# A change to a kernel

A Trainium2 kernel in raw Bass. Each change is traced through the code before it is run; then its result is given, and at the end why.

## The inputs

From the reference program:

~~~python
kernel_name = 'mk_sandwich_d2_jaxref_r4_773f9b'
~~~

The reference program's inputs, by name, type and shape:

~~~text
L0_attn_hidden_states: float32 [4, 512, 512]
L0_attn_in_proj_w: float32 [1024, 512]
L0_attn_gate_proj_w: float32 [1024, 512]
L0_attn_out_proj_w: float32 [512, 1024]
L0_attn_conv_weight: float32 [1024, 4]
L0_attn_conv_bias: float32 [1024]
L0_attn_dt_w: float32 [16, 64]
L0_attn_dt_b: float32 [16]
L0_attn_A_log: float32 [16, 64]
L0_attn_B: float32 [16, 64]
L0_attn_C: float32 [16, 64]
L0_attn_D: float32 [16, 64]
L0_ffn_gate_weight: float32 [8, 512]
L0_ffn_gate_up_weights: float32 [8, 704, 512]
L0_ffn_down_weights: float32 [8, 512, 352]
L0_ffn_shared_gate_up: float32 [1408, 512]
L0_ffn_shared_down: float32 [512, 704]
L1_attn_Wq: float32 [512, 2048]
L1_attn_Wk: float32 [512, 2048]
L1_attn_Wv: float32 [512, 2048]
L1_attn_Wa: float32 [512, 16]
L1_attn_ba: float32 [16]
L1_attn_Wb: float32 [512, 16]
L1_attn_bb: float32 [16]
L1_attn_Wg: float32 [512, 2048]
L1_attn_Wo: float32 [2048, 512]
L1_attn_qcw: float32 [2048, 4]
L1_attn_qcb: float32 [2048]
L1_attn_kcw: float32 [2048, 4]
L1_attn_kcb: float32 [2048]
L1_attn_vcw: float32 [2048, 4]
L1_attn_vcb: float32 [2048]
L1_attn_ln_w: float32 [128]
L1_attn_ln_b: float32 [128]
L1_ffn_switch_w: float32 [8, 262144]
L1_ffn_switch_b: float32 [8]
L1_ffn_w1: float32 [8, 32, 32]
L1_ffn_b1: float32 [8, 32]
L1_ffn_w2: float32 [8, 32, 32]
L1_ffn_b2: float32 [8, 32]
L1_ffn_w3: float32 [512, 512]
L1_ffn_b3: float32 [512]
~~~

## The kernel

This version passes the check below. Parts that the changes do not touch are left out, as marked.

~~~python
from contextlib import ExitStack
import concourse.bass as bass
from concourse import mybir
from concourse.alu_op_type import AluOpType as ALU
ACT = mybir.ActivationFunctionType
AX = mybir.AxisListType
F32 = mybir.dt.float32
U32 = mybir.dt.uint32
I32 = mybir.dt.int32
P = 128
DM = 512
KD = DM // P
NB = 4
SEQ = 512
TPB = SEQ // P
# ... lines 16 to 18 left out
CT = INNER // P
TAPS = 4
NE = 8
FE = 352
FT = [(0, 128), (128, 128), (256, 96)]
NSH = 2
NX = NE + NSH
# ... lines 26 to 36 left out
GATED = len(FT) - 1
UNGATED = [f for f in range(NSH * len(FT)) if f != GATED]
KEPT = [NB - 2, NB - 1]
AHEAD = 5
class Program:
    def __init__(self, nc, io):
        self.nc, self.io = nc, io
        self.lasting = ExitStack()
# ... lines 45 to 49 left out
    def swdge_sem(self, name):
        return self.lasting.enter_context(self.nc.semaphore(name))
# ... lines 52 to 59 left out
    def sb(self, stack, name, shape, dt=F32):
        return stack.enter_context(self.nc.sbuf_tensor(name, shape, dt))
    def ps(self, stack, name, shape, dt=F32):
        return stack.enter_context(self.nc.psum_tensor(name, shape, dt))
def stand(e, passed):
    e.sem_inc(passed, 1)
# ... lines 66 to 74 left out
def rstd_vector(e, ve, t, g, var, step, n):
# ... lines 76 to 80 left out
    for i in range(3):
        e.wait_ge(step, n + 4 * i + 3)
        e.tensor_tensor(t, g, g, ALU.mult).then_inc(step, 1)
        e.wait_ge(step, n + 4 * i + 4)
        e.tensor_tensor(t, t, ve, ALU.mult).then_inc(step, 1)
        e.wait_ge(step, n + 4 * i + 5)
# ... lines 87 to 93 stand in the diff
    T1 = TAPS - 1
    RS = 15
    with ExitStack() as st:
        sb = lambda n, s: pr.sb(st, "a_" + n, s)
        ps = lambda n, s: pr.ps(st, "a_ps_" + n, s)
# ... lines 99 to 113 left out
        drive = sb("drive", [P, 2, SEQ])
        skip = sb("skip", [P, 2, SEQ])
        state = sb("state", [P, 2, SEQ])
        y = sb("y", [P, TPB, DM])
# ... lines 118 to 126 stand in the diff
        first_loaded, second_loaded, out_loaded = sem("first_weights_loaded"), sem("second_weights_loaded"), sem("out_weights_loaded")
        cols_loaded, shared_loaded = sem("columns_loaded"), sem("shared_loaded")
        head_mask, dt_made, exp_made, neg_made = sem("head_mask"), sem("dt_made"), sem("exp_made"), sem("neg_made")
        pj_ready, gt_ready, dt_ready, yo_ready = sem("pj_ready"), sem("gt_ready"), sem("dt_ready"), sem("yo_ready")
        tap_done = sem("tap_done")
        conv_step = sem("conv_step")
        gt_free = sem("gt_free")
        silu_done = sem("silu_done")
        soft_step = sem("soft_step")
        pos_done = sem("pos_done")
# ... lines 137 to 152 left out
        def _(e):
# ... lines 154 to 163 left out
            e.dma_start(s_gu0[:, :, 0:2 * FE], io["w_gu"][NE]).then_inc(shared_loaded, 16)
            e.dma_start(s_gu0[:, :, 2 * FE:2 * FE + NE], io["gate_w"]).then_inc(shared_loaded, 16)
# ... lines 166 to 176 left out
            e.wait_ge(shared_loaded, 16 * 2)
        @block.gpsimd
        def _(e):
# ... lines 180 to 196 left out
            for m in range(NB * CT):
                c = m % CT
                e.wait_ge(silu_done, m + 1)
# ... lines 200 to 203 left out
        def _(e):
            def turn_tile(i, c):
                j = i * TPB + c
                e.wait_ge(x_normed, j + 1)
                if j > 0:
                    e.wait_ge(xt_done, j)
                for k in range(KD):
                    mm = e.transpose(turned[:, k, :], yn[:, c, k * P:(k + 1) * P], con["ident"][:, :])
                mm.then_inc(turn_ready, 1)
            def turn(i):
                for c in range(TPB):
                    turn_tile(i, c)
            def project_in(m):
                b, c = m // CT, m % CT
                if m >= 2:
                    e.wait_ge(conv_step, (m - 1) * T1)
                for k in range(KD):
                    mm = e.matmul(pj[c % 2][:, :], w_in[:, k, c * P:(c + 1) * P], XT[:, b, k, :],
                                  start=(k == 0), stop=(k == KD - 1))
                mm.then_inc(pj_ready, 1)
            def project_gate(m):
# ... lines 225 to 227 left out
                for k in range(KD):
                    mm = e.matmul(gt[:, :], w_gate[:, k, c * P:(c + 1) * P], XT[:, b, k, :],
                                  start=(k == 0), stop=(k == KD - 1))
                mm.then_inc(gt_ready, 1)
            def step_size(m):
                c = m % CT
                e.wait_ge(silu_done, m + 1)
                if m >= 2:
                    e.wait_ge(pos_done, m - 1)
                e.matmul(dtp[c % 2][:, :], dt_mat[:, c, :], xc[:, c, :], start=True, stop=True).then_inc(dt_ready, 1)
            def out(b, t, lo, hi):
                if lo == 0 and b * TPB + t >= 2:
                    e.wait_ge(y_free, b * TPB + t - 1)
                for c in range(lo, hi):
# ... lines 242 to 248 left out
            turn(0)
# ... lines 250 to 254 left out
            for h in range(NH2):
# ... lines 256 to 262 left out
                if h in (1, 2):
                    project_in(m)
                    step_size(m - 1)
                    turn_tile(h, 1)
                    project_gate(m)
                    turn_tile(h, 2)
                    project_in(m + 1)
                    turn_tile(h, 3)
# ... lines 271 to 281 left out
                if b < 0:
                    turn_tile(h + 1, 0)
                    step_size(m + 2)
                else:
                    between = (lambda c: turn_tile(turned_in[h], c)) if h in turned_in else (lambda c: None)
# ... lines 287 to 289 left out
                    out(b, t, CT // 2, CT)
                    between(1)
                    step_size(m + 3)
                    out(b, t + 1, 0, CT // 2)
# ... lines 294 to 302 stand in the diff
            out(NB - 1, 3, 0, CT // 2)
# ... lines 304 to 310 stand in the diff
                            (dt_w, "dt_w"), (col_b, "col_b"), (col_c, "col_c"), (col_d, "col_d")):
                e.dma_start(t[:], io[name]).then_inc(cols_loaded, 16)
            def turn_tile(i, c):
                e.wait_ge(turn_ready, i * TPB + c + 1)
                e.activation(XT[:, i % NB, :, c * P:(c + 1) * P], turned[:, :, :], ACT.Copy).then_inc(xt_done, 1)
            def turn(i):
                for c in range(TPB):
                    turn_tile(i, c)
            def first(m):
                b, c = m // CT, m % CT
                e.wait_ge(pj_ready, m + 1)
                if m >= 2:
                    e.wait_ge(silu_done, m - 1)
                e.activation(conv[:, c % 2, :], pj[c % 2][:, :], ACT.Identity, bias=conv_b[:, c:c + 1],
# ... lines 325 to 329 left out
            def silu(m):
                c = m % CT
                e.wait_ge(conv_step, (m + 1) * T1)
# ... lines 333 to 335 left out
                e.activation(xc[:, c, :], conv[:, c % 2, :], ACT.Silu).then_inc(silu_done, 1)
            def step_size(m):
                c = m % CT
                z, s = dtp[c % 2][:, :], soft[:, c % 2, :]
# ... lines 340 to 343 left out
                e.activation(pos[:, c % 2, :], z, ACT.Relu, bias=dt_b[:, c:c + 1]).then_inc(pos_done, 1)
# ... lines 345 to 354 left out
            def take_y(b, t):
# ... lines 356 to 358 left out
                e.activation(y[:, t, :], yo[t % 2][:, :], ACT.Copy, scale=0.5).then_inc(y_free, 1)
            e.wait_ge(cols_loaded, 16 * 8)
            e.activation(exp_a[:, :], a_log[:, :], ACT.Exp).then_inc(exp_made, 1)
            turn(0)
            turned_in = {0: 1, 1: 2, 2: 3, 5: NB, 7: NB + 1}
            for h in range(NH2):
# ... lines 365 to 375 left out
                between = (lambda c: turn_tile(turned_in[h], c)) if h in turned_in else (lambda c: None)
# ... lines 377 to 424 left out
        def _(e):
# ... lines 426 to 469 left out
            def taps(m):
                c = m % CT
                e.wait_ge(tap_done, m + 1)
                for s in range(1, TAPS):
                    if s > 1:
                        e.wait_ge(conv_step, m * T1 + s - 1)
                    o = conv[:, c % 2, s:SEQ]
                    e.scalar_tensor_tensor(o, pj[c % 2][:, 0:SEQ - s], conv_w[:, c, TAPS - 1 - s:TAPS - s], o,
                                           ALU.mult, ALU.add).then_inc(conv_step, 1)
            def size(m):
                i = m % 2
                e.wait_ge(soft_step, 3 * m + 3)
                e.wait_ge(pos_done, m + 1)
# ... lines 483 to 485 left out
            def driven(m):
                c, i = m % CT, m % 2
                e.wait_ge(dt_done, m + 1)
                e.wait_ge(silu_done, m + 1)
# ... lines 490 to 622 left out
class KeptShared:
    def __init__(self, XT, s_gu0):
        tiles = XT[:, :, :, :].rearrange("p b k s -> p (b k) s")
        self.w_dn = tiles[:, NB * KD - NSH * len(FT):, :].rearrange("p (i f) d -> p i f d", i=NSH)
        gated = s_gu0[:, :, :].rearrange("p k f -> p (k f)")[:, 0:len(KEPT) * SEQ]
        self.gated = gated.rearrange("p (b s) -> p b s", b=len(KEPT))
        self.acts = tiles
    def act(self, b, f):
        j = KEPT.index(b)
        if f == GATED:
            return self.gated[:, j, :]
        return self.acts[:, j * len(UNGATED) + UNGATED.index(f), :]
class ExpertRows:
    def __init__(self, pr, stack):
# ... lines 637 to 643 stand in the diff
        sb = lambda n, s, dt=F32: pr.sb(st, "b_" + n, s, dt)
        ps = lambda n, s: pr.ps(st, "b_ps_" + n, s)
        sem = lambda n: pr.sem("b_" + n)
        shape = [P, NT, NE]
        t = route_tiles(sb, NT)
        s_gu1, s_dn = sb("s_gu1", [P, KD, 2 * FE]), sb("s_dn", [P, NSH, len(FT), DM])
        hs = [sb(f"hs{i}", [P, SEQ]) for i in range(2)]
        act = sb("act", [P, NF + NB - 1, SEQ])
        gate_rows = sb("gate_rows", [NE, NB, SEQ])
# ... lines 653 to 659 left out
        tile_i, tile_f = sb("tile_i", [P, 2, NT], I32), sb("tile_f", [P, 2, NT])
        at = sb("at", [P, 2, NT], U32)
        tile_no, passed, expert_f = sb("tile_no", [P, NS]), sb("passed", [P, NS, NE - 1]), sb("expert_f", [P, NS])
# ... lines 663 to 671 stand in the diff
        rows_copied = sem("rows_copied")
        GW = FT[GATED][1]
        others = UNGATED
        tiles_of = [(b, GATED) for b in range(NB)] + [(b, f) for b in range(NB) for f in others]
        of_batch = lambda b, lo=0, hi=NF - 1: range(NB + (NF - 1) * b + lo, NB + (NF - 1) * b + hi)
        slot = lambda b, f: NF + b - 1 if f == GATED and b > 0 else f
        prefer_made, routing_made = sem("prefer_made"), sem("routing_made")
        logits_ready, counts_ready = sem("logits_ready"), sem("counts_ready")
        route = sem("route")
# ... lines 681 to 686 left out
        g_ready, u_ready = sem("g_ready"), sem("u_ready")
        silu_done = sem("silu_done")
        act_done = sem("act_done")
        y_ready = sem("y_ready")
        y_copied = sem("y_copied")
        y_stored = [sem("y_stored0"), sem("y_stored1")]
# ... lines 693 to 695 left out
        def _(e):
            e.dma_start(s_gu1[:, :, :], io["w_gu"][NE + 1]).then_inc(s_gu_loaded, 16)
# ... lines 698 to 701 left out
            for x in range(NE):
                e.dma_start(w_gu[:, x], io["w_gu"][x]).then_inc(gu_loaded, 16)
            for b in range(NB - len(KEPT)):
                for c in range(TPB):
                    e.wait_ge(y_copied, b * TPB + c + TPB + 1)
                    e.dma_start(rows(io["y_shared"], b)[:, c, :], y[c % 2][:, :]).then_inc(y_stored[c % 2], 16)
            for s in y_stored:
                e.wait_ge(s, 16 * (NT - TPB * len(KEPT)) // 2 + 16)
# ... lines 710 to 716 stand in the diff
                e.memset(t["prefer"][:, x:x + 1], float(NE - x)).then_inc(prefer_made, 1)
            e.memset(first_of_expert[:, :, :], 1.0).then_inc(prefer_made, 1)
            e.wait_ge(prefer_made, NE + 1)
# ... lines 720 to 735 left out
            e.dma_start(rt.token[:, :], io["slot_token"].rearrange("(p t) o -> p (t o)", p=P)).then_inc(token_loaded, 16)
            pr.clear_retired(e)
            e.wait_ge(token_loaded, 16)
            for i in range(2):
                e.tensor_copy(rows_in.one_token[i][:, :], rt.token[:, i:i + 1]).then_inc(first_copied, 1)
            for i in range(2):
                e.wait_ge(first_copied, i + 1)
                e.indirect_dma_start(rows_in.x[i][:, :], None, io["xn"].rearrange("b s d -> (b s) d"),
                                     bass.IndirectOffsetOnAxis(rows_in.one_token[i][:, :], 0)).then_inc(rows_in.loaded[i], 16)
        @block.tensor
        def _(e):
            def gate_logits(b):
                e.wait_ge(rows_copied, b + 1)
                for c in range(TPB):
                    mm = e.transpose(logits[:, b * TPB + c, :], gate_rows[:, b, c * P:(c + 1) * P], con["ident"][0:NE, 0:NE])
                if b == NB - 1:
                    mm.then_inc(logits_ready, 1)
            def counts():
                e.wait_ge(chosen, 1)
                for dst, mask in ((earlier, "before"), (in_tile, "ones")):
                    mm = e.matmul(dst, con[mask][:, :], t["key"][:, :, :], start=True, stop=True)
                mm.then_inc(counts_ready, 1)
            def up(s):
# ... lines 759 to 771 stand in the diff
                i, width = f // len(FT), FT[f % len(FT)][1]
                return e.matmul(y_ps[c][:, :], act[0:width, slot(b, f), c * P:(c + 1) * P], s_dn[0:width, i, f % len(FT), :],
                                start=(f == GATED), stop=(f == NF - 1))
            def downs(b):
                acts_before = 2 + of_batch(b)[-1]
                e.wait_ge(act_done, acts_before)
                for c in range(TPB):
                    e.wait_ge(y_copied, TPB * b + c + 1)
                    for f in [GATED] + others[:-1]:
                        down(b, c, f)
# ... lines 782 to 788 stand in the diff
            e.wait_ge(s_gu_loaded, 16)
            for s in of_batch(0, 2, 4):
                up(s)
            counts()
            for s in of_batch(0, 4):
                up(s)
            e.wait_ge(s_dn_loaded, 16 * NSH)
# ... lines 796 to 802 left out
        @block.scalar
        def _(e):
            def silus(of):
                for s in of:
# ... lines 807 to 816 stand in the diff
                    e.wait_ge(y_stored[c % 2], 16 * (TPB // 2 * b + c // 2) + 16)
                    e.activation(y[c % 2][:, :], y_ps[c][:, :], ACT.Copy).then_inc(y_copied, 1)
            e.preload_act_table_set("silu_and_others")
            silus(range(NB + 2))
# ... lines 821 to 831 left out
        def _(e):
            def acts(of):
                for s in of:
                    b, f = tiles_of[s]
                    width = FT[f % len(FT)][1]
                    if f == 0 and b > 0 and b not in KEPT:
                        e.wait_ge(y_ready, TPB * b + TPB)
# ... lines 839 to 845 stand in the diff
            m = softmax_front(e, logits, t, shape, route, 1)
            m = softmax_back(e, t, shape, route, m + 1)
            m = top2(e, t["score"][:, :, :], shape, t, route, m)
            e.wait_ge(route, m)
            e.tensor_tensor(t["key"][:, :, :], t["one1"][:, :, :], t["one2"][:, :, :], ALU.add).then_inc(chosen, 1)
            def of_choice(dst, table, m):
                for k, one in enumerate(("one1", "one2")):
# ... lines 853 to 855 left out
                    e.tensor_reduce(dst[:, k, :], t["rest"][:, :, :], AX.X, ALU.add).then_inc(route, 1)
                    m += 2
                return m
            m = of_choice(rt.weight, t["score"][:, :, :], m)
# ... lines 860 to 885 left out
            e.tensor_copy(rt.slot[:, :, :], slot_f[:, :, :]).then_inc(route, 1)
            e.tensor_scalar(at_f[:, :, :], slot_f[:, :, :], float(NS), None, ALU.mult).then_inc(route, 1)
            e.wait_ge(route, m + 2)
            e.tensor_scalar(tile_i[:, :, :], rt.slot[:, :, :].bitcast(I32), P.bit_length() - 1, None, ALU.arith_shift_right).then_inc(route, 1)
# ... lines 890 to 902 left out
            e.tensor_copy(rt.expert[:, :], expert_f[0:1, :]).then_inc(route, 1)
            for b in range(1, NB):
                if b == NB - 1:
                    acts(of_batch(b, 0, NF - 2))
                    for k in KEPT:
                        e.tensor_copy(kept.act(k, GATED)[0:GW, :], act[0:GW, slot(k, GATED), :]).then_inc(gated_kept, 1)
# ... lines 909 to 911 left out
def phase_moe_experts(pr, con, w_gu, gu_loaded, rt, rows_in, kept):
    nc, io = pr.nc, pr.io
    NF = len(FT)
    with ExitStack() as st:
        sb = lambda n, s, dt=F32: pr.sb(st, "x_" + n, s, dt)
        ps = lambda n, s: pr.ps(st, "x_ps_" + n, s)
# ... lines 918 to 922 left out
        hs, act, actT = two(sb, "hs", [P, FE]), two(sb, "act", [P, FE]), two(sb, "actT", [P, NF, P])
        y = two(sb, "y", [P, DM])
        g_ps, u_ps = two(ps, "g", [P, SEQ]), two(ps, "u", [P, SEQ])
        xt_ps, at_ps = ps("xt", [P, KD, P]), ps("at", [P, KD, P])
        y_ps = two(ps, "y", [P, DM])
# ... lines 928 to 932 left out
        silu_done = sem("silu_done")
        act_done = sem("act_done")
        at_ready, at_done = sem("at_ready"), sem("at_done")
        y_ready = sem("y_ready")
        y_copied = sem("y_copied")
        y_stored = [sem("y_stored0"), sem("y_stored1")]
# ... lines 939 to 948 left out
        def _(e):
            for i in range(NE):
                e.dma_start(w_dn[:, i], io["w_dn"][i]).then_inc(dn_loaded, 16)
            def store(t, par, half):
                e.wait_ge(y_copied, t + 3)
                stand(e, pr.waits_passed)
                e.dma_start(io["y_slots"][t], y[par][:, :]).then_inc(y_stored[par], 16)
            for i in range(NSH):
                e.dma_start(kept.w_dn[:, i], io["w_dn"][NE + i]).then_inc(kept_loaded, 16)
# ... lines 958 to 962 left out
        def _(e):
            for s, k in ((xt_ready, 2), (act_done, 2), (y_copied, 2), (y_stored[0], 16), (y_stored[1], 16)):
                e.sem_inc(s, k)
            def gather(t, par, half):
                e.wait_ge(xt_ready, t + 1)
                stand(e, pr.waits_passed)
                e.tensor_copy(one_token[par][:, :], rt.token[:, bass.ds(t, 1)]).then_inc(copied, 1)
# ... lines 970 to 977 left out
        def _(e):
# ... lines 979 to 983 left out
            def down(t, par):
# ... lines 985 to 987 left out
                e.wait_ge(y_copied, t + 1)
# ... lines 989 to 991 left out
                mm.then_inc(y_ready, 1)
            def tile(t, par, half):
                expert = e.value_load(rt.expert[0:1, bass.ds(t, 1)], min_val=0, max_val=NE - 1)
                e.wait_ge(xt_done, t + 1)
                e.wait_ge(act_done, t + 1)
# ... lines 997 to 1004 left out
                e.wait_ge(act_done, t + 3)
# ... lines 1006 to 1008 left out
            e.wait_ge(gu_loaded, 16 * NE)
# ... lines 1010 to 1013 left out
        def _(e):
            e.preload_act_table_set("silu_and_others")
            def copy_xT(t, par):
                e.wait_ge(xt_ready, t + 3)
                e.activation(xT[par][:, :, :], xt_ps[:, :, :], ACT.Copy).then_inc(xt_done, 1)
            def copy_y(t, par, half):
                e.wait_ge(y_ready, t + 1)
                e.wait_ge(y_stored[par], 16 * half + 16)
                e.activation(y[par][:, :], y_ps[par][:, :], ACT.Copy).then_inc(y_copied, 1)
            def tile(t, par, half):
                e.wait_ge(gu_ready, t + 1)
                e.activation(hs[par][:, :], g_ps[par][:, 0:FE], ACT.Silu).then_inc(silu_done, 1)
# ... lines 1026 to 1033 left out
        def _(e):
            def tile(t, par, half):
                e.wait_ge(gu_ready, t + 1)
                e.wait_ge(silu_done, t + 1)
                e.tensor_tensor(act[par][:, :], hs[par][:, :], u_ps[par][:, 0:FE], ALU.mult).then_inc(act_done, 1)
                e.wait_ge(at_ready, t + 1)
                for f0, n, width in ((0, NF - 1, P), (NF - 1, 1, FT[-1][1])):
                    e.tensor_copy(actT[par][0:width, f0:f0 + n, :], at_ps[0:width, f0:f0 + n, :]).then_inc(at_done, 1)
# ... lines 1042 to 1060 left out
def phase_moe_out(pr, con, XT, rt, tab, first, kept):
    nc, io = pr.nc, pr.io
    T1 = TAPS - 1
    UNITS = 3 * HG
    PJ = 3
    STAGES = 4
    with ExitStack() as st:
# ... lines 1068 to 1089 left out
        pj = [pr.ps(st, f"o_ps_pj{i}", [P, SEQ]) for i in range(PJ)]
        shared_loaded, x_loaded = [sem(f"shared_loaded{i}") for i in range(2)], [sem(f"x_loaded{i}") for i in range(2)]
# ... lines 1092 to 1102 left out
        middle_made, cum_copied, rows_ready, rows_copied, rows_stored = sem("middle_made"), sem("cum_copied"), sem("rows_ready"), sem("rows_copied"), sem("rows_stored")
        pj_ready, tap_done, conv_step, silu_done = sem("pj_ready"), sem("tap_done"), sem("conv_step"), sem("silu_done")
# ... lines 1105 to 1113 left out
        def _(e):
            def load(b):
                e.dma_start(shared[b % 2][:, :, :], rows(io["y_shared"], b)).then_inc(shared_loaded[b % 2], 16)
# ... lines 1117 to 1125 left out
            for b in range(NB):
# ... lines 1127 to 1129 left out
                e.dma_start(io["xt_d"][b], XT[:, b, :, :]).then_inc(xt_stored, 16)
# ... lines 1131 to 1151 left out
            e.wait_ge(rows_copied, 1)
# ... lines 1153 to 1160 left out
        def _(e):
            for b in range(NB):
                if b >= 2:
                    e.wait_ge(y_done, TPB * (b - 1))
                for c in range(TPB):
                    for k in range(2):
                        n = b * TPB + c
                        e.indirect_dma_start(picked[b % 2][k][:, c, :], None, io["y_slots"].rearrange("t p d -> (t p) d"),
                                             bass.IndirectOffsetOnAxis(rt.slot[:, k, n:n + 1], 0)).then_inc(picked_loaded[b % 2][c], 16)
# ... lines 1170 to 1180 left out
        def _(e):
            def down(i):
# ... lines 1183 to 1186 left out
                for f in order:
                    width = FT[f % len(FT)][1]
# ... lines 1189 to 1191 left out
            def turn(b):
                for c in range(TPB):
                    j = b * TPB + c
                    e.wait_ge(x_normed, j + 1)
                    if j >= 2:
                        e.wait_ge(xt_done, j - 1)
                    for k in range(KD):
                        mm = e.transpose(turned[c % 2][:, k, :], xn[:, c, k * P:(k + 1) * P], con["ident"][:, :])
                    mm.then_inc(turn_ready, 1)
            def gate_logits(b):
                e.wait_ge(ab_loaded, 32)
                e.wait_ge(xt_done, TPB * (b + 1))
                if b == 1:
                    e.wait_ge(z0_done, 1)
                for c in range(TPB):
                    for k in range(KD):
                        mm = e.matmul(z_ps[:, b * TPB + c, :], XT[:, b, k, c * P:(c + 1) * P], w_ab[:, k, :],
                                      start=(k == 0), stop=(k == KD - 1))
                mm.then_inc(z_ready, 1)
            def unit(u):
# ... lines 1212 to 1216 left out
                if u >= PJ:
                    e.wait_ge(conv_step, T1 * (u - PJ + 1))
# ... lines 1219 to 1259 left out
        def _(e):
            def scale(b, src, dst, mv_ready, mv, ln, rs, nb, ln_done, rstd, offset, normed):
# ... lines 1262 to 1267 left out
                for c in range(TPB):
                    e.activation(dst[:, c, :], src[:, c, :], ACT.Identity, bias=nb[:, c:c + 1], scale=rs[:, c:c + 1]).then_inc(normed, 1)
# ... lines 1270 to 1277 left out
            def take_turned(b):
                for c in range(TPB):
                    e.wait_ge(turn_ready, b * TPB + c + 1)
                    e.activation(XT[:, b, :, c * P:(c + 1) * P], turned[c % 2][:, :, :], ACT.Copy).then_inc(xt_done, 1)
# ... lines 1282 to 1288 left out
            def silu(u):
                e.wait_ge(conv_step, T1 * (u + 1))
                e.activation(dest(u), dest(u), ACT.Silu).then_inc(silu_done, 1)
            def take_down(i):
# ... lines 1293 to 1296 left out
                e.activation(first.conv[:, i % STAGES, :], pj[i % PJ][:, :], ACT.Copy).then_inc(down_copied, 1)
# ... lines 1298 to 1315 left out
            for b in range(1, NB):
# ... lines 1317 to 1326 left out
                if b == 2:
                    e.wait_ge(cum0_ready, 1)
                    e.activation(cum0, cum_ps[0][:, 0:TPB * HG], ACT.Copy).then_inc(cum0_copied, 1)
# ... lines 1330 to 1332 left out
                if b == 2:
                    e.wait_ge(row0_ready, 1)
                    e.activation(row0, cum_ps[2][0:TPB * HG, 0:P], ACT.Copy).then_inc(row0_copied, 1)
# ... lines 1336 to 1345 left out
            e.activation(cum.rearrange("p i m -> p (i m)"), cum_ps[0], ACT.Copy).then_inc(cum_copied, 1)
# ... lines 1347 to 1350 left out
            e.activation(cum_rows[:, :, :], turned[0][:, 0:2, :], ACT.Copy).then_inc(rows_copied, 1)
        @block.vector
        def _(e):
# ... lines 1354 to 1363 left out
            def sums(b):
                i = b % 2
                weight = lambda k, c: rt.weight[:, k, b * TPB + c:b * TPB + c + 1]
                e.wait_ge(shared_loaded[i], 16 * (b // 2 + 1))
# ... lines 1368 to 1382 left out
            def taps(u):
                m, h = u // HG, u % HG
                e.wait_ge(tap_done, u + 1)
                for s in range(1, TAPS):
                    if s > 1:
                        e.wait_ge(conv_step, T1 * u + s - 1)
                    o = dest(u)[:, s:SEQ]
                    e.scalar_tensor_tensor(o, pj[u % PJ][:, 0:SEQ - s], first.conv_t[0][:, m, h, TAPS - 1 - s:TAPS - s], o,
                                           ALU.mult, ALU.add).then_inc(conv_step, 1)
# ... lines 1392 to 1433 left out
            taps(UNITS - 1)
            e.wait_ge(logs_done, 2 * NG)
            e.wait_ge(cum_copied, 1)
# ... lines 1437 to 1448 stand in the diff
           ("gain", "decay_before", "decay_upto", "decay_all")}
    tab["not_yet"] = pr.sb(stack, "c_not_yet", [P, P])
    tab["G"] = pr.sb(stack, "c_G", [P, TPB, HG, P])
    tab["xs1"] = pr.sb(stack, "c_xs1", [P, KD, SEQ])
    return tab
def phase_delta(pr, con, XT, tab, given):
# ... lines 1455 to 1468 left out
    with ExitStack() as st:
        sb = lambda n, s: pr.sb(st, "c_" + n, s)
        ps = lambda n, s: pr.ps(st, "c_ps_" + n, s)
        sem = lambda n: pr.sem("c_" + n)
        w, conv_t = given.w, given.conv_t
        in_XT = [XT[:, b, :, :].rearrange("p c (h m) -> p c h m", h=HG) for b in range(NB)]
        ln_w, ln_b = sb("ln_w", [P, DH]), sb("ln_b", [P, DH])
        xs = [given.xs0, tab["xs1"]]
        heads = [given.heads, {m: sb(f"{m}T1", [P, HG, SEQ]) for m in "kq"}]
# ... lines 1478 to 1480 left out
        gain, before, upto, whole = ([tab[k][:, r // NB, r % NB] for r in range(NR)] for k in ("gain", "decay_before", "decay_upto", "decay_all"))
# ... lines 1482 to 1484 left out
        R, T = sb("R", [P, TPB, HG, P]), sb("T", [P, TPB, HG, P])
# ... lines 1486 to 1500 left out
        pj = [ps(f"pj{i}", [P, SEQ]) for i in range(2)]
        kk_ps, kq_ps, d_ps, z_ps, r_ps, t_ps = (ps(k, [P, SEQ]) for k in ("kk", "kq", "d", "z", "r", "t"))
        by_head = lambda bank: bank[:, :].rearrange("p (h m) -> p h m", h=HG)
        kk, kq, d4, z4, r4, t4 = (by_head(x) for x in (kk_ps, kq_ps, d_ps, z_ps, r_ps, t_ps))
        gate_bank = lambda xb, i: z_ps if i == 1 else pj[(xb + i) % 2]
# ... lines 1506 to 1512 left out
        bank_of = [[pj[(s + u + (u > HG + 1)) % 2] for u in range(CONVS)] for s in range(2)]
# ... lines 1514 to 1528 left out
        conv_step = sem("conv_step")
        silu_done, v_first_done = sem("silu_done"), sem("v_first_done")
# ... lines 1531 to 1564 left out
        def _(e):
# ... lines 1566 to 1569 left out
            def w_here(m, hg):
                e.wait_ge(w_loaded[m], 16 * hg + 16)
                e.sem_inc(w_ready[m], NB)
# ... lines 1573 to 1577 left out
            e.sem_inc(cum_loaded, 16)
            for i in range(2):
                e.sem_inc(xs_loaded[i], 16)
                e.sem_inc(ct_loaded[i], 16)
            for m in "kqvg":
                e.sem_inc(w_loaded[m], 16)
            for m in "kqvg":
                w_here(m, 0)
            for r in range(NR):
# ... lines 1587 to 1596 left out
                if r + 2 < NR:
                    e.wait_ge(gp_ready, TPB * r + TPB)
                    e.wait_ge(conv_step, TAP_STEPS * (CONVS * (r + 1) + 2))
# ... lines 1600 to 1634 left out
        def _(e):
            for s, k in ((conv_step, (CONVS + 2) * TAP_STEPS), (silu_done, CONVS + 4), (ot_done, 2), (ot_stored, 16),
                         (pj_ready, CONVS), (tap_done, CONVS), (cum_masked, TPB), (G_biased, TPB)):
                e.sem_inc(s, k)
# ... lines 1639 to 1693 left out
        def _(e):
            def unit(q, xb, u, halves_=(0, 1), xs_at=None, ks=None):
                for half in halves_:
                    if half == 0:
# ... lines 1698 to 1709 left out
                        elif u == HG + 3:
                            e.wait_ge(conv_step, TAP_STEPS * (CONVS * q + u))
                        else:
                            e.wait_ge(conv_step, TAP_STEPS * (CONVS * q + u + 1))
# ... lines 1714 to 1717 left out
            def gate_piece(r, xb, i, last):
                if i == 0:
# ... lines 1720 to 1722 left out
                    e.wait_ge(conv_step, TAP_STEPS * (CONVS * (r + 1) + (2 if last else 4)))
# ... lines 1724 to 1728 left out
                else:
                    e.wait_ge(g_copied, TPB * r + i - 1)
                    if i == TPB - 1 and not last:
                        e.wait_ge(conv_step, TAP_STEPS * (CONVS * (r + 1) + 5))
# ... lines 1733 to 1735 left out
            def out_part(n, of):
                for h in of:
                    if h == 0:
                        e.wait_ge(ahead_loaded[n], 16)
                        if n == 0:
                            e.wait_ge(conv_step, TAP_STEPS * (CONVS * (NR - 1) + CONVS + 1))
# ... lines 1742 to 1758 left out
            def a_round(r, buf, half, last=False):
# ... lines 1760 to 1769 left out
                e.wait_ge(silu_done, CONVS * r + 2 * HG + 4)
# ... lines 1771 to 1796 left out
                e.wait_ge(silu_done, CONVS * r + CONVS + 4)
# ... lines 1798 to 1821 left out
                def r_blocks():
# ... lines 1823 to 1826 left out
                    if not last:
                        e.wait_ge(conv_step, TAP_STEPS * (CONVS * (r + 1) + HG + 2))
# ... lines 1829 to 1886 left out
                for c in range(TPB):
# ... lines 1888 to 1912 left out
                    if c == 0 and not last:
                        e.wait_ge(conv_step, TAP_STEPS * (CONVS * (r + 1) + 2 * HG))
# ... lines 1915 to 1939 left out
        def _(e):
# ... lines 1941 to 1943 left out
            def tap(q, buf, u, ct_at):
# ... lines 1945 to 1948 left out
                e.wait_ge(silu_done, CONVS * q + u + 1)
                e.activation(conv[:, u % 4, :], bank_of[buf][u][:, :], ACT.Identity, bias=conv_t[buf][:, m, h, TAPS:TAPS + 1],
                             scale=conv_t[buf][:, m, h, TAPS - 1:TAPS]).then_inc(tap_done, 1)
            def silu(q, buf, u):
                e.wait_ge(conv_step, TAP_STEPS * (CONVS * q + u + 3))
                e.activation(heads[buf]["kqv"[u // HG]][:, u % HG, :], conv[:, u % 4, :], ACT.Silu).then_inc(silu_done, 1)
            def store(n, dst):
                e.wait_ge(ot_ready, n + 1)
                e.wait_ge(ot_stored, 16 * n + 16)
                e.activation(oT[:, :, :], d4, ACT.Copy).then_inc(ot_done, 1)
                e.wait_ge(ot_done, n + 3)
                e.dma_start(dst, oT[:, :, :]).then_inc(ot_stored, 16)
# ... lines 1961 to 1973 left out
            def keep(n):
                e.wait_ge(ahead_ready, n + 1)
                e.activation(given.kept_out(n), ahead_bank[n][:, :], ACT.Copy).then_inc(ahead_kept, 1)
            ot_round = io["ot_d"].rearrange("g b c p h m -> (g b) c p h m")
            def a_round(r, buf, half, last=False):
# ... lines 1979 to 1991 left out
                for c in range(TPB):
# ... lines 1993 to 1998 left out
                    for q in range(TPB):
                        on_q = slice(32 * q, 32 * q + 32)
                        e.activation(corners[on_q, c, :, :], negL[on_q, c, :, on_q], ACT.Copy).then_inc(corner_cut, 1)
# ... lines 2002 to 2238 left out
def phase_out(pr, con, XT, given):
# ... lines 2240 to 2242 left out
    with ExitStack() as st:
        sb = lambda n, s: pr.sb(st, "d_" + n, s)
        ps = lambda n, s: pr.ps(st, "d_ps_" + n, s)
# ... lines 2246 to 2296 left out
        logits_ready, route, exp_done = sem("logits_ready"), sem("route"), sem("exp_done")
        diag_done = sem("diag_done")
        h_ready, gelu_done, o_ready, mixed_done = sem("h_ready"), sem("gelu_done"), sem("o_ready"), sem("mixed_done")
        z_ready, z_added, z_stats, z_means, z_step, z_normed, out_done = (sem("z_" + k) for k in ("ready", "added", "stats", "means", "step", "normed", "out_done"))
# ... lines 2301 to 2305 left out
        def _(e):
# ... lines 2307 to 2333 left out
            for dst, name in ((w1, "w1"), (w2, "w2"), (b1, "b1"), (b2, "b2")):
                e.dma_start(dst[:], io[name]).then_inc(loaded, 16)
# ... lines 2336 to 2373 left out
        def _(e):
# ... lines 2375 to 2385 left out
            def turn(n):
                e.wait_ge(x_normed, n + 1)
                if n >= 1:
                    e.wait_ge(xt_done, n)
                for k in range(KD):
                    mm = e.transpose(turned[:, k, :], xn[n % 2][:, k * P:(k + 1) * P], con["ident"][:, :])
                mm.then_inc(turn_ready, 1)
# ... lines 2393 to 2442 left out
            e.sem_inc(yo_ready, AHEAD)
# ... lines 2444 to 2489 left out
        def _(e):
            def take_turned(n):
                e.wait_ge(turn_ready, n + 1)
                e.activation(XT[:, n // TPB, :, n % TPB * P:(n % TPB + 1) * P], turned[:, :, :], ACT.Copy).then_inc(xt_done, 1)
            def scale(n, dst, src, means, mv, ln_done, ln, rstd, rs, offset, nb, normed):
# ... lines 2495 to 2500 left out
                e.activation(dst, src, ACT.Identity, bias=nb[:, 0:1], scale=rs[:, 0:1]).then_inc(normed, 1)
# ... lines 2502 to 2564 left out
        def _(e):
# ... lines 2566 to 2621 left out
            def choose(b):
                m = ROUTE_STEPS * b + ROUTE_BACK
                def pick(dst, table, of, step):
# ... lines 2625 to 2628 left out
                    e.tensor_reduce(dst, chosen[i][:, :, :], AX.X, ALU.add).then_inc(route, 1)
                    return step + 2
                def pick_bias(dst, table, of, step):
# ... lines 2632 to 2634 left out
                    e.tensor_reduce(dst, chosen[0][:, 0, :], AX.X, ALU.add).then_inc(route, 1)
                    return step + 2
                def by_block(dst, first, second, step):
                    e.wait_ge(route, step)
                    e.tensor_scalar(dst, t[first][:, 0, :], odd_block[:, 0:1], None, ALU.mult).then_inc(route, 1)
                    e.wait_ge(route, step + 1)
                    e.scalar_tensor_tensor(dst, t[second][:, 0, :], odd_block[:, 1:2], dst, ALU.mult, ALU.add).then_inc(route, 1)
# ... lines 2642 to 2771 left out
def program(nc, io):
# ... lines 2773 to 2780 left out
    pr = Program(nc, io)
    with pr.lasting as lasting:
        con = constants(pr, lasting)
        XT = pr.sb(lasting, "XT", [P, NB, KD, SEQ])
        with ExitStack() as first:
            rt = Routing(pr, first)
# ... lines 2787 to 2795 stand in the diff
                tab = gate_tables(pr, tables)
                phase_moe_out(pr, con, XT, rt, tab, given, kept)
                pr.retire_sems()
                phase_delta(pr, con, XT, tab, given)
            pr.retire_sems()
            phase_out(pr, con, XT, given)
def host_layout(d):
    import numpy as np
    col = lambda a: np.ascontiguousarray(np.asarray(a).reshape(CT, P).T)
# ... lines 2805 to 2812 left out
    o["conv_b"] = col(g["L0_attn_conv_bias"])
    o["dt_w"] = col(g["L0_attn_dt_w"])
    o["dt_b"] = col(np.repeat(g["L0_attn_dt_b"], 64))
    o["a_log"] = col(g["L0_attn_A_log"])
    o["col_b"], o["col_c"], o["col_d"] = col(g["L0_attn_B"]), col(g["L0_attn_C"]), col(g["L0_attn_D"])
    sgu, sdn = g["L0_ffn_shared_gate_up"], g["L0_ffn_shared_down"]
    fs = NSH * FE
    gu = np.concatenate([g["L0_ffn_gate_up_weights"]] + [
        np.concatenate([sgu[i * FE:(i + 1) * FE], sgu[fs + i * FE:fs + (i + 1) * FE]])[None] for i in range(NSH)])
    o["w_gu"] = np.ascontiguousarray(gu.transpose(0, 2, 1).reshape(NX, KD, P, 2 * FE).transpose(0, 2, 1, 3))
    dn = np.concatenate([g["L0_ffn_down_weights"]] + [sdn[None, :, i * FE:(i + 1) * FE] for i in range(NSH)])
    rows_in = np.zeros((NX, len(FT) * P, DM), dn.dtype)
    rows_in[:, :FE] = dn.transpose(0, 2, 1)
    o["w_dn"] = np.ascontiguousarray(rows_in.reshape(NX, len(FT), P, DM).transpose(0, 2, 1, 3))
# ... lines 2827 to 2857 left out
~~~

## The check

Each version is built for the chip and then run in the instruction-level simulator with its race detector on. The run must end, and the outputs must be finite and agree with the reference within bounds. A version can fail by a data race, a semaphore race, a deadlock, NaN or inf, wrong values, a read of memory that it has not written, or a refusal by the build. The simulator fills memory that was never written with NaN and refuses most reads of bytes that still belong to an earlier tile.

## Change 1, to the kernel above

~~~diff
--- before.py
+++ after.py
@@ -87,7 +87,7 @@
         e.tensor_scalar(t, t, -0.5, 1.5, ALU.mult, ALU.add).then_inc(step, 1)
         e.wait_ge(step, n + 4 * i + 6)
         e.tensor_tensor(g, g, t, ALU.mult).then_inc(step, 1)
-def phase_ssm(pr, con, XT, s_gu0):
+def phase_ssm(pr, con, XT, s_gu0, early):
     nc, io = pr.nc, pr.io
     NH2 = 2 * NB
     HT = CT // 2
@@ -118,9 +118,8 @@
         x, yn = sb("x", [P, TPB, DM]), sb("yn", [P, TPB, DM])
         st_, mv = sb("st", [P, TPB, 6]), sb("mv", [P, TPB, 2])
         ve, rt, rs = sb("ve", [P, TPB]), sb("rt", [P, TPB]), sb("rs", [P, TPB])
-        pj = [ps(f"pj{i}", [P, SEQ]) for i in range(2)]
+        pj, dtp = early[0:2], early[2:4]
         gt = ps("gt", [P, SEQ])
-        dtp = [ps(f"dtp{i}", [P, SEQ]) for i in range(2)]
         yo = [ps(f"yo{i}", [P, DM]) for i in range(2)]
         turned = ps("tp", [P, KD, P])
         made = sem("constants_made")
@@ -294,9 +293,16 @@
                     between(2)
                     out(b, t + 1, CT // 2, CT)
                     between(3)
+            def shared_up(b, dst, col, n):
+                for k in range(KD):
+                    e.matmul(dst[0:n, :], s_gu0[:, k, col:col + n], XT[:, b, k, :], start=(k == 0), stop=(k == KD - 1))
+            lo, width = FT[GATED]
             out(NB - 1, 0, 0, CT)
             out(NB - 1, 1, 0, CT)
             out(NB - 1, 2, 0, CT // 2)
+            e.wait_ge(shared_loaded, 16 * 2)
+            e.wait_ge(conv_step, NB * CT * T1)
+            shared_up(0, pj[0], lo, width)
             turn_tile(NB + 2, 0)
             out(NB - 1, 2, CT // 2, CT)
             turn_tile(NB + 2, 1)
@@ -304,7 +310,14 @@
             turn_tile(NB + 2, 2)
             out(NB - 1, 3, CT // 2, CT)
             turn_tile(NB + 2, 3)
-            turn(NB + 3)
+            e.wait_ge(pos_done, NB * CT)
+            shared_up(0, dtp[0], FE + lo, width + NE)
+            turn_tile(NB + 3, 0)
+            shared_up(1, pj[1], lo, width)
+            turn_tile(NB + 3, 1)
+            shared_up(1, dtp[1], FE + lo, width + NE)
+            turn_tile(NB + 3, 2)
+            turn_tile(NB + 3, 3)
         @block.scalar
         def _(e):
             for t, name in ((conv_w, "conv_w"), (conv_b, "conv_b"), (dt_b, "dt_b"), (a_log, "a_log"),
@@ -637,7 +650,7 @@
         self.x = [pr.sb(stack, f"x_x{i}", [P, DM]) for i in range(2)]
         self.one_token = [pr.sb(stack, f"x_one_token{i}", [P, 1], U32) for i in range(2)]
         self.loaded = [pr.swdge_sem(f"x_x_loaded{i}") for i in range(2)]
-def phase_moe_shared(pr, con, XT, w_gu, gu_loaded, rt, s_gu0, rows_in, kept):
+def phase_moe_shared(pr, con, XT, w_gu, gu_loaded, rt, s_gu0, rows_in, kept, early):
     nc, io = pr.nc, pr.io
     NF = NSH * len(FT)
     with ExitStack() as st:
@@ -663,9 +676,9 @@
         token_id = sb("token_id", [P, NT], I32)
         no_token = sb("no_token", [P, NS], U32)
         one_at, one_id = [sb(f"one_at{k}", [P, 1], U32) for k in range(2)], sb("one_id", [P, 1], I32)
-        g_ps = [ps(f"g{i}", [P, SEQ]) for i in range(2)]
-        u_ps = [ps(f"u{i}", [P, SEQ]) for i in range(2)]
         y_ps = [ps(f"y{i}", [P, DM]) for i in range(TPB)]
+        g_of = lambda s: y_ps[3] if s == 2 else early[s % 2]
+        u_of = lambda s: y_ps[1] if s == 2 else early[2 + s % 2]
         as_tiles = lambda bank: bank[:, 0:NT * NE].rearrange("p (t e) -> p t e", e=NE)
         logits, earlier, in_tile = as_tiles(y_ps[0]), as_tiles(y_ps[1]), as_tiles(y_ps[2])
         s_gu_loaded, s_dn_loaded = sem("s_gu_loaded"), sem("s_dn_loaded")
@@ -710,7 +723,7 @@
             e.wait_ge(token_loaded, 16)
         @block.gpsimd
         def _(e):
-            for s, k in ((route, 1), (act_done, 2), (y_ready, TPB), (y_copied, TPB), (y_stored[0], 16), (y_stored[1], 16)):
+            for s, k in ((route, 1), (act_done, 2), (g_ready, 2), (u_ready, 2), (y_ready, TPB), (y_copied, TPB), (y_stored[0], 16), (y_stored[1], 16)):
                 e.sem_inc(s, k)
             e.memset(no_token[:, :], 0).then_inc(routing_made, 1)
             for x in range(NE):
@@ -759,13 +772,14 @@
                 b, f = tiles_of[s]
                 lo, width = FT[f % len(FT)]
                 s_gu = s_gu0 if f < len(FT) else s_gu1
-                e.wait_ge(act_done, s + 1)
-                if 2 <= s < NB + 2:
+                if s > 2:
+                    e.wait_ge(act_done, s + 1)
+                if 2 < s < NB + 2:
                     e.wait_ge(rows_copied, s - 1)
-                for dst, col, ready in ((g_ps, lo, g_ready), (u_ps, FE + lo, u_ready)):
-                    n = width + NE if f == GATED and dst is u_ps else width
+                for dst, col, ready in ((g_of(s), lo, g_ready), (u_of(s), FE + lo, u_ready)):
+                    n = width + NE if f == GATED and ready is u_ready else width
                     for k in range(KD):
-                        mm = e.matmul(dst[s % 2][0:n, :], s_gu[:, k, col:col + n], XT[:, b, k, :],
+                        mm = e.matmul(dst[0:n, :], s_gu[:, k, col:col + n], XT[:, b, k, :],
                                       start=(k == 0), stop=(k == KD - 1))
                     mm.then_inc(ready, 1)
             def down(b, c, f):
@@ -782,7 +796,7 @@
                 e.wait_ge(act_done, acts_before + 1)
                 for c in range(TPB):
                     down(b, c, NF - 1).then_inc(y_ready, 1)
-            for s in range(NB + 2):
+            for s in range(2, NB + 2):
                 up(s)
                 if s >= 2:
                     gate_logits(s - 2)
@@ -807,10 +821,10 @@
                     f = tiles_of[s][1]
                     width = FT[f % len(FT)][1]
                     e.wait_ge(g_ready, s + 1)
-                    e.activation(hs[s % 2][0:width, :], g_ps[s % 2][0:width, :], ACT.Silu).then_inc(silu_done, 1)
+                    e.activation(hs[s % 2][0:width, :], g_of(s)[0:width, :], ACT.Silu).then_inc(silu_done, 1)
                     if f == GATED:
                         e.wait_ge(u_ready, s + 1)
-                        e.activation(gate_rows[:, s, :], u_ps[s % 2][GW:GW + NE, :], ACT.Copy).then_inc(rows_copied, 1)
+                        e.activation(gate_rows[:, s, :], u_of(s)[GW:GW + NE, :], ACT.Copy).then_inc(rows_copied, 1)
             def copies(b):
                 for c in range(TPB):
                     e.wait_ge(y_ready, TPB * b + c + TPB + 1)
@@ -839,7 +853,7 @@
                     e.wait_ge(u_ready, s + 1)
                     e.wait_ge(silu_done, s + 1)
                     dst = kept.act(b, f) if b in KEPT and f != GATED else act[:, slot(b, f), :]
-                    e.tensor_tensor(dst[0:width, :], hs[s % 2][0:width, :], u_ps[s % 2][0:width, :], ALU.mult).then_inc(act_done, 1)
+                    e.tensor_tensor(dst[0:width, :], hs[s % 2][0:width, :], u_of(s)[0:width, :], ALU.mult).then_inc(act_done, 1)
             acts(range(NB + 2))
             e.wait_ge(prefer_made, NE + 2)
             e.wait_ge(logits_ready, 1)
@@ -1437,12 +1451,13 @@
             e.wait_ge(G0_biased, TPB)
             flat = lambda a: a[:, :, :, :, :].rearrange("p g b c h -> p (g b c h)")
             e.tensor_tensor(flat(tab["gain"]), flat(log_beta), cum.rearrange("p i m -> p (i m)"), ALU.subtract).then_inc(tables_done, 1)
-def phase_moe(pr, con, XT, rt, s_gu0, kept):
+def phase_moe(pr, con, XT, rt, s_gu0, kept, early, banks):
     with ExitStack() as weights:
         w_gu = pr.sb(weights, "b_w_gu", [P, NE, KD, 2 * FE])
         gu_loaded = pr.sem("b_gu_loaded")
         rows_in = ExpertRows(pr, weights)
-        phase_moe_shared(pr, con, XT, w_gu, gu_loaded, rt, s_gu0, rows_in, kept)
+        phase_moe_shared(pr, con, XT, w_gu, gu_loaded, rt, s_gu0, rows_in, kept, early)
+        banks.close()
         phase_moe_experts(pr, con, w_gu, gu_loaded, rt, rows_in, kept)
 def gate_tables(pr, stack):
     tab = {k: pr.sb(stack, k + "_all", [P, NG, NB, TPB, HG]) for k in
@@ -2787,9 +2802,11 @@
             with ExitStack() as shared:
                 s_gu0 = pr.sb(shared, "s_gu0", [P, KD, 2 * FE + NE])
                 kept = KeptShared(XT, s_gu0)
-                phase_ssm(pr, con, XT, s_gu0)
+                banks = ExitStack()
+                early = [pr.ps(banks, f"early{i}", [P, SEQ]) for i in range(4)]
+                phase_ssm(pr, con, XT, s_gu0, early)
                 pr.retire_sems()
-                phase_moe(pr, con, XT, rt, s_gu0, kept)
+                phase_moe(pr, con, XT, rt, s_gu0, kept, early, banks)
             pr.retire_sems()
             given = DeltaInput(pr, first)
             with ExitStack() as tables:
~~~

### Trace

1. The hunks in order.
   - `phase_ssm` takes `early`. `pj, dtp = early[0:2], early[2:4]` replaces four local PSUM banks.
   - The tensor tail of that phase gains waits on `shared_loaded`, `conv_step` and `pos_done`. It also gains four `shared_up` groups, and `turn(NB + 3)` is unrolled around them.
   - `phase_moe_shared` takes `early`. `g_of` and `u_of` give `early[s % 2]` and `early[2 + s % 2]`, except `y_ps[3]` and `y_ps[1]` at s=2.
   - The gpsimd presets gain `(g_ready, 2), (u_ready, 2)`.
   - `up` waits `act_done` only for s > 2 and `rows_copied` only for 2 < s < 6. The first loop becomes `range(2, NB + 2)`.
   - The scalar and vector readers use `g_of` and `u_of`.
   - `phase_moe` calls `banks.close()` between the shared and expert phases, and `program` allocates the four banks.

2. PSUM count. The ssm phase holds 4 early banks, `gt`, two `yo` and `turned` ([P, 4, 128] fp32, 2 KiB), so 8 banks. The shared phase holds 4 early plus 4 `y_ps`, again 8. The expert phase needs g 2, u 2, `xt`, `at` and y 2, which is 8, and `banks.close()` runs before it. PSUM fits in all three.

3. Shapes of `shared_up`. `FT[GATED]` is (256, 96), so the g columns are 256..351. The u columns are 608..711, and `s_gu0` is 2*352+8 = 712 wide. Outputs cover 96 and 104 partitions by 512 columns, one bank each, with SBUF operands. The first k has `start` set. These are the operands that `up(0)` and `up(1)` used, since `tiles_of` begins (0, GATED), (1, GATED).

4. Is `s_gu0` loaded when the tensor queue reads it? Two DMAs each add 16 to `shared_loaded`, and `e.wait_ge(shared_loaded, 16 * 2)` stands before the first group. The sync queue waits for the same 32. The full count means both have landed.

5. Does `shared_up(0, ...)` read the final `XT[:, 0]`? That slot holds turn i=4, tiles j=16..19. The printed scalar table has `7: NB + 1`; assuming the tensor queue mirrors it (its table is left out), the last earlier turn is j=23, which waited `xt_done` >= 23. So 16..19 are written. `shared_up(1, ...)` needs j=20..23, and it follows `turn_tile(NB + 2, 0)`, which waits `xt_done` >= 24. Both reads are covered.

6. Are the old readers of `pj` finished? `taps(m)` adds T1 to `conv_step` per m, and it first waits `tap_done`, which comes after the scalar read in `first(m)`. `e.wait_ge(conv_step, NB * CT * T1)` therefore requires every tap. It cannot block for ever: `step_size` on the tensor queue waits `silu_done` m+1, and `silu(m)` needs `(m + 1) * T1`, so the last step size already required that count.

7. Are the old readers of `dtp` finished? The printed last use in scalar `step_size` is the Relu that raises `pos_done`, and ScalarE is strict FIFO. `pos_done` >= NB*CT covers all m. The final `out` pieces depend on `size`, which itself waits `pos_done`, so there is no cycle here. Lines 340 to 343 are left out, but the reuse guard in tensor `step_size` is the same semaphore.

8. Do the early results complete before the next phase? They carry no increment. Matmuls complete in program order, as the Trainium skill's TensorE page states, and transposes (NB+3, 2) and (NB+3, 3) follow them. The scalar queue waits `turn_ready` for those. The block end then separates the phases.

9. Bank reuse in the shared phase.
   - `up(3)` writes early[1] and early[3]. It waits `act_done` >= 4 (preset 2 plus acts 0 and 1) and `rows_copied` >= 2.
   - `up(4)` waits 5 and 3, so s=0 has been read. `up(5)` waits 6 and 4, so s=3 has been read.
   - For s=2, `y_ps[1]` is next written by `counts()`, after `chosen`, which the vector queue raises after all first acts and `logits_ready`. The latter needs `rows_copied` through 4. `y_ps[3]` is next written in `downs(0)`, after a larger `act_done`.
   
   The data in these banks is ordered once the counts mean what they should.

10. Do the counts mean that? Take `g_ready`. One writer is gpsimd: `e.sem_inc(s, k)` with k=2, at the start of the block. The other is the tensor queue through `mm.then_inc(ready, 1)`. Its first call is `up(2)`. With `if s > 2:` and `if 2 < s < NB + 2:`, s=2 takes no wait on either semaphore. The lines before that loop are only definitions. So nothing orders the +1 of `up(2)` after the +2 of gpsimd.

11. Which waits see this? The scalar queue at s=0 waits `g_ready` >= 1. If gpsimd goes first, the value is 2 and the preset meets it. If `up(2)` goes first, the value is 1 and the matmul meets it. The same holds on the scalar queue for `e.wait_ge(u_ready, s + 1)` at s=0, and on the vector queue for its `u_ready` wait. At s=1 the threshold of 2 needs the preset, and at s=2 the threshold of 3 needs both. So exactly the s=0 waits can be met by either of two unordered increments.

12. Does another line close it? Before the change, `up(0)` waited `act_done` >= 1, so every increment from the tensor queue came after a gpsimd preset. `y_ready` still has such an order: its tensor increments follow a wait on `y_copied`, whose preset comes later in the same list. `up(2)` has no such line. The effect spreads: if `up(2)` meets both s=0 waits, `silu(0)` and `acts(0)` may run and add to `act_done` before its preset of 2.

13. Would values suffer? The s=0 data was finished in the earlier phase, so an early pass of the s=0 wait reads good data. For s=1 and later, `up(3)` needs `act_done` 4, which cannot be reached without the preset. The outputs look right on either order. In time, gpsimd's few increments very probably precede four 512-column matmuls. The weakness is only in the meaning of the semaphore.

14. Remaining places. The loops `of_batch` and `downs` keep their order. `s_gu0` and `XT` are not rewritten before the later readers. No SBUF is added.

15. Weighing. The banks, loads and XT reads are each closed by a printed wait. The one open place is `g_ready` and `u_ready`, where the preset and `up(2)` increment without order and the waits for 1 can be met by either. The forecast is a semaphore race reported in `phase_moe_shared`. The remaining doubt is that the data is harmless and the preset almost always comes first in time.

Verdict before the run: it fails with a semaphore race (chance of passing: 35 in 100).

### Result

The version failed with a semaphore race.

~~~text
SemaphoreRace: Activation (I-3610) waits for semaphore $168 b_g_ready >= 1, which can be met by PE (I-3323) (incremented it to 1) and also by Pool (I-3196) (incremented it to 3): on hardware the wait may pass after either.
~~~

## Trying a fix

Steps 10 to 12 found it: PE's I-3323 is up(2), raising b_g_ready to 1; Pool's I-3196 is the preset of 2, reaching 3. `if s > 2:` removed the order. Restoring act_done >= 3 also protects hs[0], which acts(0) reads and silu(2) overwrites.

~~~diff
--- before.py
+++ after.py
@@ -773,6 +773,5 @@
                 lo, width = FT[f % len(FT)]
                 s_gu = s_gu0 if f < len(FT) else s_gu1
-                if s > 2:
-                    e.wait_ge(act_done, s + 1)
+                e.wait_ge(act_done, s + 1)
                 if 2 < s < NB + 2:
                     e.wait_ge(rows_copied, s - 1)
~~~

up(2) now waits for act_done 3, Pool's 2 plus acts(0). acts(0) follows the u_ready preset directly and the g_ready preset through silu(0), so Pool alone meets both waits for 1. Neither silu(0) nor acts(0) needs up(2), so no cycle arises. The early groups and spare banks stay, and no space is added. The remaining risk is a fault in the first phase's tail or in left-out lines. Chance of passing: 88 in 100.

The patched version passed the check.

The pass confirms that the restored wait orders `up(2)` behind the presets, which cures the reported race; the patched version was not run on a chip. That the line also protects `hs[0]` follows from the code, since no run reported that race. The forecast's "both waits for 1" are three waits, one on `g_ready` and two on `u_ready`. Given up is the overlap of `up(2)` with `acts(0)`, though its spare banks need no such order.

## Why change 1 failed

The rule, from the message: no wait may be meetable by either of two unordered increments. Before the change `g_ready` had no preset at all, and PE alone raised it, after Pool's `act_done` preset.

For the reported wait only the checker objects: `shared_up` filled the s=0 banks in the earlier phase, so passing on either increment reads finished data. That follows from the code; not run on a chip.

The trace in hindsight. The forecast was right, by the real cause. Steps 10 and 11 decided it.

Step 13 is false at "very probably precede": in the reported run PE incremented before Pool. It is also false at "The outputs look right on either order" and "The weakness is only in the meaning of the semaphore", and step 15 at "The one open place" and "the data is harmless". `silu` at s=2 rewrites `hs[0]`, and without the `act_done` wait in `up(2)`, `g_ready` >= 3 does not show that `acts(0)` has read it. Step 9 checked banks only. That second race was never reported; the patched version closes it by the code, through the same line.

Step 5 rested on a left-out tensor table, so step 15 also goes too far where it says that the XT reads are closed by a printed wait: the `xt_done` waits are printed, but the place of the earlier turns on the tensor queue is not.

To carry over. When early work lets an instruction skip a wait, list everything that wait ordered: the presets of the semaphores it increments, and the reuse of buffers such as `hs` by the engines that its increment releases.
